# A change to a kernel

A Trainium2 kernel in raw Bass. Each change is traced through the code before it is run; then its result is given, and at the end why.

## The inputs

The reference program's inputs, by name, type and shape:

~~~text
x: float32 [1250, 768]
src: int32 [20000]
dst: int32 [20000]
edge_type_3: int32 [20000]
L0_gnn_W_fc: float32 [64, 64]
L0_gnn_attn_l: float32 [12, 64]
L0_gnn_attn_r: float32 [12, 64]
L0_gnn_W_res: float32 [64, 64]
L0_ffn_router_w: float32 [8, 768]
L0_ffn_w1: float32 [8, 768, 384]
L0_ffn_b1: float32 [8, 384]
L0_ffn_w2: float32 [8, 384, 768]
L0_ffn_b2: float32 [8, 768]
L1_gnn_W1: float32 [3, 768, 768]
L1_gnn_q1: float32 [768, 4]
L1_gnn_k1: float32 [768, 4]
L1_gnn_b1: float32 [768]
L1_gnn_W2: float32 [3, 768, 768]
L1_gnn_q2: float32 [768, 1]
L1_gnn_k2: float32 [768, 1]
L1_gnn_b2: float32 [768]
L1_ffn_g1: float32 [768]
L1_ffn_b1: float32 [768]
L1_ffn_g2: float32 [768]
L1_ffn_b2: float32 [768]
L1_ffn_Wr: float32 [768]
L1_ffn_br: float32 []
L1_ffn_Wq: float32 [768, 768]
L1_ffn_bq: float32 [768]
L1_ffn_Wk: float32 [768, 768]
L1_ffn_bk: float32 [768]
L1_ffn_Wv: float32 [768, 768]
L1_ffn_bv: float32 [768]
L1_ffn_Wo: float32 [768, 768]
L1_ffn_bo: float32 [768]
L1_ffn_Wm: float32 [768, 768]
L1_ffn_bm: float32 [768]
L1_ffn_W1: float32 [768, 384]
L1_ffn_bf1: float32 [384]
L1_ffn_W2: float32 [384, 768]
L1_ffn_bf2: float32 [768]
~~~

## The kernel

This version passes the check below. Parts that the changes do not touch are left out, as marked.

~~~python
from contextlib import ExitStack
import numpy as np
import concourse.bass as bass
from concourse import mybir
F32 = mybir.dt.float32
BF16 = mybir.dt.bfloat16
U16 = mybir.dt.uint16
I32 = mybir.dt.int32
FR = mybir.dt.float32r
ALU = mybir.AluOpType
ACT = mybir.ActivationFunctionType
AX_X = mybir.AxisListType.X
N = 1250
D = 768
E = 20000
R = 3
TP = 125
NT = N // TP
P = 128
ET = E // TP
EH = ET // 2
KEYS = R * N
KT = KEYS // TP
# ... lines 24 to 27 left out
SPLIT = ((0, 112), (112, TP))
# ... lines 29 to 38 left out
    def sb(self, name, shape, dt=F32, side="left"):
        return self.ctx.enter_context(self.nc.sbuf_tensor(name, shape, dt, side=side))
    def ps(self, name, shape):
        return self.ctx.enter_context(self.nc.psum_tensor(name, shape, F32))
    def sem(self, name):
        handle = self.nc.alloc_semaphore(name, self.g.semaphore_ids[self.g.semaphores_used])
        self.g.semaphores_used += 1
        self.g.semaphores_live += 1
        self.ctx.callback(self.give_back, handle)
        return handle
# ... lines 49 to 53 left out
    def sems(self, name, n):
        return [self.sem(f"{name}{i}") for i in range(n)]
# ... lines 56 to 58 left out
    return bass.AP(tensor=ap.tensor, offset=offset, ap=[[0, partitions], [1, width]])
def chain(engine, sem):
    count = [0]
    def link(instruction):
        count[0] += 1
        instruction.then_inc(sem, 1)
        engine.wait_ge(sem, count[0])
# ... lines 66 to 81 left out
        self.counts = [s.sb(f"counts{i}", [TP, NT, 3 * TP], U16, side="right") for i in range(2)]
# ... lines 83 to 91 left out
        sb, sem = s.sb, s.sem
# ... lines 93 to 96 left out
        span = sb("span", [EH, 4], F32)
        span_diag = sb("span_diag", [EH, 4, EH], F32)
        ones = sb("count_ones", [EH, KT], F32)
# ... lines 100 to 114 left out
        far, counts, far_out, counts_out = stores.far, stores.counts, stores.far_out, stores.counts_out
# ... lines 116 to 123 left out
        v_chain = sem("v_chain")
# ... lines 125 to 360 left out
        last = pe.transpose(out[c // 3][:, (c % 3) * TP:(c % 3 + 1) * TP], rows[:, t, c * 128:(c + 1) * 128],
                            g.ident[0:TP, 0:TP])
    last.then_inc(tiled, 1)
def normalize(g, tag, src, dst, dstT, gamma=None, beta=None, eps=1e-5, beside=None, stats=None, ahead=None, stored=None):
# ... lines 365 to 374 left out
        v_chain, inv_done, root_done = s.sem(f"{tag}_chain"), s.sem(f"{tag}_inv_done"), s.sem(f"{tag}_root_done")
# ... lines 376 to 465 left out
        offset = s.sb("zn_offset", [TP, NT])
        affine = s.sb("zn_affine", [P, 2, D])
        banks = [[s.ps(f"zn_turn{i}{j}", [128, 512]) for j in range(2)] for i in range(2)]
        v_chain, inv_done, root_done = s.sem("zn_chain"), s.sem("zn_inv_done"), s.sem("zn_root_done")
# ... lines 470 to 531 left out
        last = dve.bn_stats(g.row_stats[:, t, i, :], rows[:, t, i * 384:(i + 1) * 384])
    return last
def project_gat(g, hT, w_fc, w_res, attn_l, attn_r, ft, res, ks, qd):
    H, DH = 12, 64
# ... lines 536 to 538 left out
        pair = s.sb("gat_pair", [128, 2, 128])
# ... lines 540 to 551 left out
        counts = [s.sb(f"gat_counts{i}", [TP, KEYS], U16) for i in range(3)]
        counts_in, summed, v_chain = s.sems("gat_counts_in", 3), s.sem("gat_summed"), s.sem("gat_vc")
# ... lines 554 to 646 left out
def greatest(g, tag, heads, group, row, mask_of, ks, qd, ks_low, shifted, score_of=None, beside=None,
             junk=None):
    CH = ks.shape[2]
    rels = CH // heads
# ... lines 651 to 653 left out
    with ExitStack() as ctx:
# ... lines 655 to 662 left out
        low = s.sb(f"{tag}_low", [CH, 1])
# ... lines 664 to 675 left out
        junked, v_chain, low_scaled = s.sem(f"{tag}_junked"), s.sem(f"{tag}_vc"), s.sem(f"{tag}_low_scaled")
# ... lines 677 to 744 left out
        def _(sp):
# ... lines 746 to 749 left out
            def load_rows(n):
                if n >= RB:
                    sp.wait_ge(junked, (n - RB + 1) * NT * group)
                src = bass.AP(tensor=g.rows_dram.tensor, offset=n * group * N, ap=[[0, P], [N, group], [1, N]])
                sp.dma_start(row[n % RB], src).then_inc(row_in[n % RB], 16)
# ... lines 755 to 779 left out
        def _(dve):
# ... lines 781 to 820 left out
            for r in range(rels):
                at = slice(r * heads, (r + 1) * heads)
# ... lines 823 to 826 left out
class RelationWeights:
    def __init__(self, s, g, layers, weights):
# ... lines 829 to 834 left out
        self.qk_in, self.chunk_in = s.sem("relw_qk_in"), s.sems("relw_chunk_in", 2)
        self.turned, self.copied, self.made = s.sem("relw_turned"), s.sem("relw_copied"), s.sem("relw_made")
        self.taken = s.sem("relw_taken")
        self.steps = [(n, r, c) for n in range(len(layers)) for r in range(R) for c in range(KC)]
# ... lines 839 to 851 left out
    def tensor(self, pe):
        pe.wait_ge(self.qk_in, 32 * len(self.layers))
        for i in range(len(self.steps) + 1):
# ... lines 855 to 862 left out
            if i >= 1:
                n, r, c = self.steps[i - 1]
                H2 = 2 * self.weights[n].shape[4]
                at = (r * KC + c) * H2
# ... lines 867 to 874 left out
    def scalar(self, act):
        for i in range(len(self.steps)):
# ... lines 877 to 883 left out
            if (i + 1) % (R * KC) == 0:
                n = i // (R * KC)
                H = self.weights[n].shape[4]
                act.wait_ge(self.made, i + 1)
                for r in range(R):
                    at = r * KC * 2 * H
# ... lines 890 to 894 left out
class RelationValues:
    def __init__(self, s, g, tag, hT, w, b, bias):
        self.g, self.hT, self.w, self.b, self.bias = g, hT, w, b, bias
# ... lines 898 to 901 left out
        self.w_in, self.made, self.out = s.sems(f"{tag}_w_in", 2), s.sem(f"{tag}_made"), s.sem(f"{tag}_taken")
        self.sent = s.sems(f"{tag}_sent", 3)
# ... lines 904 to 906 left out
    def load(self, act):
        self.load_w(act, 0)
        self.load_w(act, 1)
        act.dma_start(self.bias[:, :], rows_of(self.b, P, 0, D)).then_inc(self.bias_in, 16)
# ... lines 911 to 929 left out
    def scalar(self, act):
# ... lines 931 to 935 left out
        for n in range(R * NT):
            r, t = divmod(n, NT)
            act.wait_ge(self.made, n + 1)
            if t == NT - 1 and r + 2 < R:
# ... lines 940 to 948 left out
            if n == R * NT - 4:
                self.keep_late(act)
        send(R * NT - 1)
        for i in range(3):
            act.wait_ge(self.sent[i], R * NT // 3 * 16)
class WideRelationValues:
    HALF = D // 2
    def __init__(self, s, g, tag, parts, w, b, bias, stage):
        self.g, self.parts, self.w, self.b, self.bias, self.stage = g, parts, w, b, bias, stage
        self.raw = [s.sb(f"{tag}_raw{i}", [128, KC, self.HALF]) for i in range(2)]
        self.w_parts = [[s.sb(f"{tag}_w{i}{j}", [128, KC, self.HALF], FR) for j in range(2)] for i in range(2)]
        self.out_ps = [s.ps(f"{tag}_out{i}", [TP, 512]) for i in range(4)]
        self.bias_in, self.bias_added = s.sem(f"{tag}_bias_in"), s.sem(f"{tag}_bias_added")
        self.raw_in, self.high, self.low = s.sems(f"{tag}_raw_in", 2), s.sem(f"{tag}_high"), s.sem(f"{tag}_low")
        self.made, self.out = s.sem(f"{tag}_made"), s.sem(f"{tag}_out_taken")
        self.sent, self.ends_set = s.sems(f"{tag}_sent", 4), s.sem(f"{tag}_ends_set")
        self.halves = [(r, a) for r in range(R) for a in range(2)]
    def load_half(self, act, k):
        r, a = self.halves[k]
        act.dma_start(self.raw[k % 2][:, :, :], self.w[r, :, a * self.HALF:(a + 1) * self.HALF]
                      .rearrange("(c p) f -> p c f", p=128)).then_inc(self.raw_in[k % 2], 16)
    def load(self, act):
        self.load_half(act, 0)
        self.load_half(act, 1)
        act.dma_start(self.bias[:, :], rows_of(self.b, P, 0, D)).then_inc(self.bias_in, 16)
    def pool(self, pool):
# ... lines 975 to 977 left out
        for k in range(len(self.halves)):
            pool.wait_ge(self.high, k + 1)
            pool.tensor_tensor(self.w_parts[k % 2][1][:, :, :], self.raw[k % 2][:, :, :],
                               self.w_parts[k % 2][0][:, :, :].bitcast(F32), op=ALU.subtract).then_inc(self.low, 1)
            if k == 1:
                pool.wait_ge(self.bias_in, 16)
                for t in range(NT):
                    x_t = self.g.x[:, t, :]
                    pool.tensor_tensor(x_t, x_t, self.bias[0:TP, :], op=ALU.add).then_inc(self.bias_added, 1)
        pool.wait_ge(self.bias_added, NT)
    def tensor(self, pe):
        for n in range(len(self.halves) * NT):
            k, t = divmod(n, NT)
            if t == 0:
                pe.wait_ge(self.high, k + 1)
                pe.wait_ge(self.low, k + 1)
# ... lines 994 to 997 left out
            for c in range(KC):
                last = three(pe, self.out_ps[n % 4][:, 0:self.HALF], [x[:, c, t, 0:TP] for x in self.parts],
                             [x[:, c, :] for x in self.w_parts[k % 2]], c == 0, c == KC - 1)
            last.then_inc(self.made, 1)
    def scalar(self, act):
        def make_high(k):
# ... lines 1004 to 1006 left out
            act.activation(self.w_parts[k % 2][0][:, :, :], self.raw[k % 2][:, :, :], ACT.Copy).then_inc(self.high, 1)
        def send(n):
# ... lines 1009 to 1011 left out
            act.dma_start(self.g.values_dram[r, t, :, a * self.HALF:(a + 1) * self.HALF],
                          self.stage[n % 4]).then_inc(self.sent[n % 4], 16)
        steps = len(self.halves) * NT
        make_high(0)
        for n in range(steps):
            k, t = divmod(n, NT)
            if t == 1 and k + 1 < len(self.halves):
                make_high(k + 1)
            if t == 5 and k + 2 < len(self.halves):
                act.wait_ge(self.high, k + 1)
                act.wait_ge(self.low, k + 1)
                self.load_half(act, k + 2)
            act.wait_ge(self.made, n + 1)
            if n < 4:
                act.wait_ge(self.ends_set, n + 1)
            else:
                act.wait_ge(self.sent[n % 4], n // 4 * 16)
            act.activation(self.stage[n % 4][0:TP, :], self.out_ps[n % 4][:, 0:self.HALF], ACT.Copy).then_inc(self.out, 1)
            if n >= 1:
                send(n - 1)
            if n == steps - 8:
                self.keep_late(act)
        send(steps - 1)
# ... lines 1035 to 1199 stand in the diff
    WIDTH = ft.shape[3]
    DV = WIDTH - 1
    pieces = [(0, 512), (512, 1024), (1024, N)]
    steps = [(h, t) for h in range(H) for t in range(NT)]
    COPY, TURN, TAKE = 3, 5, 7
    HALF = NT // 2
    with ExitStack() as ctx:
        s = Scope(g, ctx)
        rows_all = [s.sb(f"{tag}_rows{i}", [P, 2, N]) for i in range(2)]
        rows = [x[0:TP, :, :] for x in rows_all]
        shiftedT = rows[1][0:2 * H, 0, :]
        masks = g.far_u[:, :, :].rearrange("p t n -> p (t n)").bitcast(F32)
        high = [masks[:, i * N:(i + 1) * N] for i in range(NT // 2)]
        lowb = [s.sb(f"{tag}_lowb{i}", [TP, N])[:, :] for i in range(4)]
        HB, LB = len(high), len(lowb)
        sumsT = s.sb(f"{tag}_sumsT", [WIDTH, N])
        recip = s.sb(f"{tag}_recip", [TP, NT])
        shares = s.sb(f"{tag}_shares", [TP, NT, DV])
        acc = [s.ps(f"{tag}_acc{i}", [128, 3, 512]) for i in range(2)]
        back = s.ps(f"{tag}_back", [TP, 2, 512])
        turned, copied, rows_out = s.sem(f"{tag}_turned"), s.sem(f"{tag}_copied"), s.sem(f"{tag}_rows_out")
        rows_in = s.sems(f"{tag}_rows_in", 2)
        exp_done, max_done, wts_done = s.sem(f"{tag}_exp"), s.sem(f"{tag}_max"), s.sem(f"{tag}_wts_done")
        multiplied, sums_out, sums_turned = s.sem(f"{tag}_multiplied"), s.sem(f"{tag}_sums_out"), s.sem(f"{tag}_sums_turned")
        taken, v_chain = s.sem(f"{tag}_taken"), s.sem(f"{tag}_vc")
# ... lines 1225 to 1229 left out
        wts = high
        @block.tensor
        def _(pe):
            for t in range(NT):
                last = pe.transpose(acc[1][0:2 * H, t // 4, (t % 4) * TP:(t % 4 + 1) * TP],
                                    shifted[:, t, :, :].rearrange("p a c -> p (a c)"), g.ident[0:TP, 0:TP])
            last.then_inc(turned, 1)
            pe.wait_ge(copied, 2)
            def turn_sums(h):
# ... lines 1239 to 1241 left out
                for d in range(NT):
                    last = pe.transpose(back[:, d // HALF, (d % HALF) * WIDTH:(d % HALF + 1) * WIDTH],
                                        sumsT[:, d * TP:(d + 1) * TP], g.ident[0:WIDTH, 0:WIDTH])
                last.then_inc(sums_turned, 1)
            for i, (h, t) in enumerate(steps):
                if t == 0 and h >= 2:
                    pe.wait_ge(sums_out, h - 1)
                pe.wait_ge(wts_done, i + 1)
                for b, (c0, c1) in enumerate(pieces):
                    last = pe.matmul(acc[h % 2][0:WIDTH, b, 0:c1 - c0], ft[:, t, h, :], wts[i % HB][:, c0:c1],
# ... lines 1252 to 1257 left out
        def _(act):
            act.wait_ge(turned, 1)
            act.activation(shiftedT[:, 0:8 * TP].rearrange("p (a b) -> p a b", a=2), acc[1][0:2 * H, 0:2, 0:4 * TP],
                           ACT.Copy).then_inc(copied, 1)
            act.activation(shiftedT[:, 8 * TP:N], acc[1][0:2 * H, 2, 0:2 * TP], ACT.Copy).then_inc(copied, 1)
            def copy_sums(h):
# ... lines 1264 to 1266 left out
                act.activation(sumsT[:, :], acc[h % 2][0:WIDTH, :, :].rearrange("p a b -> p (a b)")[:, 0:N],
                               ACT.Copy).then_inc(sums_out, 1)
            for i, (h, t) in enumerate(steps):
                if t == 0:
                    act.wait_ge(rows_in[h % 2], h // 2 * 16 + 16)
                if i >= HB:
                    act.wait_ge(multiplied, i - HB + 1)
                if i >= LB:
                    act.wait_ge(max_done, i - LB + 1)
                act.activation(high[i % HB], rows[h % 2][:, 0, :], ACT.Exp, bias=ks[:, t, h:h + 1])
                act.activation(lowb[i % LB], rows[h % 2][:, 1, :], ACT.Exp,
                               bias=ks_low[:, t, h:h + 1]).then_inc(exp_done, 1)
# ... lines 1279 to 1282 left out
        def _(dve):
            link = chain(dve, v_chain)
            def larger(i):
                dve.wait_ge(exp_done, i + 1)
                dve.tensor_tensor(high[i % HB], high[i % HB], lowb[i % LB],
                                  op=ALU.max).then_inc(max_done, 1)
            def take_out(h):
                dve.wait_ge(sums_turned, h + 1)
                by_tile = back[:, :, 0:HALF * WIDTH].rearrange("p a (d w) -> p a d w", w=WIDTH)
                link(dve.tensor_scalar(recip[:, :].rearrange("p (a d) -> p a d", a=2), by_tile[:, :, :, DV], 1e-16, None,
                                       op0=ALU.add))
                link(dve.reciprocal(recip[:, :], recip[:, :]))
                link(dve.tensor_tensor(shares[:, :, :].rearrange("p (a d) w -> p a d w", a=2), by_tile[:, :, :, 0:DV],
                                       recip[:, :].rearrange("p (a d) -> p a d", a=2).unsqueeze(3)
                                       .to_broadcast([TP, 2, HALF, DV]), op=ALU.mult))
                at = slice(h * DV, (h + 1) * DV)
                dve.tensor_tensor(res[:, :, at], res[:, :, at], shares[:, :, :], op=ALU.add).then_inc(taken, 1)
            larger(0)
            for i, (h, t) in enumerate(steps):
# ... lines 1302 to 1304 left out
                dve.scalar_tensor_tensor(out=wts[i % HB], in0=high[i % HB], scalar=1.0,
                                         in1=g.counts_u[:, t, :], op0=ALU.min, op1=ALU.mult).then_inc(wts_done, 1)
# ... lines 1307 to 1311 left out
        def _(sp):
# ... lines 1313 to 1315 left out
            for h in range(H):
                if h >= 2:
                    sp.wait_ge(exp_done, (h - 1) * NT)
                src = bass.AP(tensor=g.rows_dram.tensor, offset=h * N, ap=[[0, P], [H * N, 2], [1, N]])
                sp.dma_start(rows_all[h % 2][:, :, :], src).then_inc(rows_in[h % 2], 16)
# ... lines 1321 to 1328 left out
def attend_wide(g, tag, ks, ks_low, shifted, room, finish):
    CH = ks.shape[2]
    SPAN = 4
    units = [(d, min(d + SPAN, NT)) for d in range(0, NT, SPAN)]
    W = SPAN * TP
    COLS = D + 2
    pieces = [(0, 512), (512, COLS)]
    steps = [(u, r, t) for u in range(len(units)) for t in range(NT) for r in range(CH)]
    per_unit = NT * CH
    with ExitStack() as ctx:
        s = Scope(g, ctx)
        flat = room[:, :, :].rearrange("p t d -> p (t d)")
        rows_all = [flat[:, i * 2 * CH * W:(i + 1) * 2 * CH * W].rearrange("p (r i w) -> p r i w", r=CH, i=2)
                    for i in range(2)]
        rows = [x[0:TP, :, :, :] for x in rows_all]
        high = [s.sb(f"{tag}_high{i}", [TP, W]) for i in range(4)]
        lowb = [s.sb(f"{tag}_lowb{i}", [TP, W]) for i in range(3)]
        HB, LB, PB = len(high), len(lowb), 3
        wts = high
# ... lines 1348 to 1351 left out
        recip = s.sb(f"{tag}_recip", [TP, SPAN])
        counts_all = s.sb(f"{tag}_counts", [P, NT, KEYS], U16)
        counts = counts_all[0:TP, :, :]
        acc = s.ps(f"{tag}_acc", [TP, SPAN, 2, 512])
        rows_in, counts_in, value_in = s.sems(f"{tag}_rows_in", 2), s.sems(f"{tag}_counts_in", NT), s.sems(f"{tag}_value_in", 3)
        exp_done, max_done, wts_done = s.sem(f"{tag}_exp"), s.sem(f"{tag}_max"), s.sem(f"{tag}_wts_done")
        value_high, wts_high = s.sem(f"{tag}_value_high"), s.sem(f"{tag}_wts_high")
        value_low, wts_low = s.sem(f"{tag}_value_low"), s.sem(f"{tag}_wts_low")
        multiplied, acc_out, v_chain, ends = s.sem(f"{tag}_multiplied"), s.sem(f"{tag}_acc_out"), s.sem(f"{tag}_vc"), s.sem(f"{tag}_ends")
# ... lines 1361 to 1366 left out
        def load_counts(sp, i):
            u, t = i // per_unit, i % per_unit // R
            if i % R or u >= len(units):
                return
            k0, k1 = [units[u][0] * TP * R, units[u][1] * TP * R]
            for a, b in SPLIT:
                sp.dma_start(counts_all[a:b, t, k0:k1], g.counts_dram[a:b, t, k0:k1]).then_inc(counts_in[t], 16)
        @block.tensor
        def _(pe):
            for i, (u, r, t) in enumerate(steps):
                d0, d1 = units[u]
                first, final = i % per_unit == 0, i % per_unit == per_unit - 1
                if first and u >= 1:
                    pe.wait_ge(acc_out, u)
# ... lines 1381 to 1388 left out
        def _(act):
            act.wait_ge(ends, 3)
            def weigh(i):
                u, r, t = steps[i]
                w = (units[u][1] - units[u][0]) * TP
                if i % per_unit == 0:
                    act.wait_ge(rows_in[u % 2], u // 2 * 16 * CH + 16 * CH)
                if i >= HB:
                    act.wait_ge(wts_low, i - HB + 1)
                if i >= LB:
                    act.wait_ge(max_done, i - LB + 1)
                act.activation(high[i % HB][:, 0:w], rows[u % 2][:, r, 0, 0:w], ACT.Exp, bias=ks[:, t, r:r + 1])
                act.activation(lowb[i % LB][:, 0:w], rows[u % 2][:, r, 1, 0:w], ACT.Exp,
                               bias=ks_low[:, t, r:r + 1]).then_inc(exp_done, 1)
# ... lines 1403 to 1415 left out
        def _(dve):
            link = chain(dve, v_chain)
            def take_out(u):
                d0, d1 = units[u]
                dve.wait_ge(multiplied, (u + 1) * per_unit)
                c0 = pieces[1][0]
                link(dve.tensor_scalar(recip[:, 0:d1 - d0], acc[:, 0:d1 - d0, 1, D - c0], 1e-16, None, op0=ALU.add))
                link(dve.reciprocal(recip[:, 0:d1 - d0], recip[:, 0:d1 - d0]))
                for d in range(d1 - d0):
                    for b, (c0, c1) in enumerate(pieces):
                        c1 = min(c1, D)
                        last = finish(dve, 0, d0 + d, c0, c1, acc[:, d, b, 0:c1 - c0], recip[:, d:d + 1])
                last.then_inc(acc_out, 1)
                dve.wait_ge(acc_out, u + 1)
                for d in range(d0, d1):
                    last = row_stats(dve, g, g.x, d)
                last.then_inc(stats_done, 1)
            def weigh(i):
                u, r, t = steps[i]
                d0, d1 = units[u]
# ... lines 1436 to 1461 left out
        def _(sp):
            def load_rows(u):
                d0, d1 = units[u]
                w = (d1 - d0) * TP
                for r in range(CH):
                    src = bass.AP(tensor=g.shift_dram.tensor, offset=r * N + d0 * TP, ap=[[0, P], [CH * N, 2], [1, w]])
                    sp.dma_start(rows_all[u % 2][:, r, :, 0:w], src).then_inc(rows_in[u % 2], 16)
# ... lines 1469 to 1485 left out
def gat_layer(g, x, src, dst, etype, w_fc, w_res, attn_l, attn_r, layers, weights):
    nc = g.nc
    H, DH = 12, 64
# ... lines 1489 to 1493 left out
        ks = s.sb("gat_ks", [TP, NT, H])
        qd = s.sb("gat_qd", [TP, NT, H])
        ks_low = s.sb("gat_ks_low", [TP, NT, H])
        shifted = s.sb("gat_shifted", [TP, NT, 2, H])
# ... lines 1498 to 1520 left out
def scratch(g):
    nc = g.nc
    g.far_dram = nc.dram_tensor("far_dram", (KEYS + (P - TP) * R, N), BF16).ap()
    g.counts_dram = nc.dram_tensor("counts_dram", (TP, NT, KEYS), U16).ap()
    g.rows_dram = nc.dram_tensor("rows_dram", (24, N), F32).ap()
    g.shift_dram = nc.dram_tensor("shift_dram", (24, N), F32).ap()
# ... lines 1527 to 1531 left out
    g.values_dram = nc.dram_tensor("values_dram", (R, NT, P, D), F32).ap()
# ... lines 1533 to 1535 left out
        X, rows, F = w1.shape
# ... lines 1537 to 1545 left out
        at = slice(e % 2 * self.size, (e % 2 + 1) * self.size)
        return [x[:, at] for x in self.parts[n]]
    def split(self, pool, n, e, high_done, high_count, ready):
        high, low = self.parts_of(n, e)
# ... lines 1550 to 1559 left out
        self.rows = s.sb("logit_rows", [X, N])
        self.row_ps = s.ps("logit_row", [X, 3, 512])
        self.w_in, self.w_turned, self.w_copied = s.sem("logit_w_in"), s.sem("logit_w_turned"), s.sem("logit_w_copied")
        self.high, self.low = s.sem("logit_high"), s.sem("logit_low")
# ... lines 1564 to 1608 left out
    def finish(self, pe):
        X = self.X
        pe.wait_ge(self.rows_out, len(TOKENS))
        for t in range(NT):
            last = pe.transpose(self.logit_ps[0:TP, t * X:(t + 1) * X], self.rows[:, t * TP:(t + 1) * TP],
                                self.g.ident[0:X, 0:X])
        last.then_inc(self.made, 1)
        pe.wait_ge(self.made, 1)
# ... lines 1617 to 1622 left out
        before = s.sb("route_before", [TP, X, X])
        top = s.sb("route_top", [TP, NT])
        v_chain, before_done, shifted, exp_done = s.sem("route_vc"), s.sem("route_before_done"), s.sem("route_shifted"), s.sem("route_exp")
# ... lines 1626 to 1664 left out
    pe.matmul(out, still[0], moving[0], start=first, stop=False)
    pe.matmul(out, still[0], moving[1], start=False, stop=False)
    return pe.matmul(out, still[1], moving[0], start=False, stop=final)
# ... lines 1668 to 1674 left out
        ones = s.sb("slot_ones", [TP, TP])
        place = s.sb("slot_place", [TP, NT, X])
        total = s.sb("slot_total", [TP, NT + 1, X])
        steps = s.sb("slot_steps", [TP, X, NT])
# ... lines 1679 to 1685 left out
        after = s.sb("slot_after", [1, X - 1, SLOT_TILES])
# ... lines 1687 to 1689 left out
        ps = [s.ps(f"slot_ps{i}", [TP, 512]) for i in range(2)]
        bias_ps = [s.ps(f"slot_bias{i}", [TP, 2, 512]) for i in range(2)]
        made, counted, v_chain, placed, b2_in = (s.sem(f"slot_{x}") for x in ("made", "counted", "vc", "placed", "b2_in"))
# ... lines 1693 to 1787 left out
def experts(g, b1, expert_weights, table):
    X, F = b1.shape
    FC = F // 128
    with ExitStack() as ctx:
# ... lines 1792 to 1794 left out
        rows = [s.sb(f"moe_rows{u}", [P, D]) for u in range(2)]
# ... lines 1796 to 1804 left out
        rows_in, turned, high_out, low_out = s.sems("moe_rows_in", 2), s.sem("moe_turned"), s.sem("moe_high_out"), s.sem("moe_low_out")
# ... lines 1806 to 1836 left out
        def _(pe):
# ... lines 1838 to 1871 left out
            final = pe.snap(last_pair(pe))
# ... lines 1873 to 1893 left out
        def _(dve):
# ... lines 1895 to 1915 left out
            def take_out(i, u):
                dve.wait_ge(down_done, i * 2 + (u + 1))
                dve.wait_ge(sent[u], i * 16 + 16)
                dve.tensor_copy(out_sb[u][:, :].rearrange("p (a b) -> p a b", a=2), wide_ps[u][0:P, :, 0:384]
                                ).then_inc(taken, 1)
            final = dve.snap(last_pair(dve))
# ... lines 1922 to 1940 left out
        def _(act):
            def load_rows(i, u):
                act.dma_start(rows[u][:, :], g.sorted_dram[bass.ds((i * 2 + u) * P, P), :]).then_inc(rows_in[u], 16)
# ... lines 1944 to 1946 left out
            def send(i, u):
                act.wait_ge(taken, i * 2 + (u + 3))
                act.dma_start(g.slot_dram[bass.ds((i * 2 + u) * P, P), :], out_sb[u][:, :]).then_inc(sent[u], 16)
            for u in range(2):
                act.dma_start(rows[u][:, :], g.sorted_dram[u * P:(u + 1) * P, :]).then_inc(rows_in[u], 16)
# ... lines 1952 to 1955 left out
            final = act.snap(last_pair(act))
            for u in range(2):
                act.wait_ge(turned, u + 1)
                act.dma_start(rows[u][:, :], g.sorted_dram[(u + 2) * P:(u + 3) * P, :]).then_inc(rows_in[u], 16)
# ... lines 1960 to 1971 left out
            for u in range(2):
                act.wait_ge(sent[u], final * 16 + 32)
                act.wait_ge(rows_in[u], final * 16 + 32)
            act.nop().then_inc(all_sent, 1)
def combine(g, slots, gates):
    with ExitStack() as ctx:
        s = Scope(g, ctx)
        rows = [s.sb(f"comb_rows{i}", [TP, D]) for i in range(6)]
        stats_done = s.sem("comb_stats")
        rows_in, added = [s.software_sem(f"comb_rows_in{i}") for i in range(6)], s.sem("comb_added")
        block = s.block()
        steps = [(c, t) for c in range(2) for t in range(NT)]
        @block.gpsimd
        def _(pool):
            for i, (c, t) in enumerate(steps):
                if i >= 6:
                    pool.wait_ge(added, i - 5)
                pool.indirect_dma_start(out=rows[i % 6][:, :], out_offset=None, in_=g.slot_dram,
                                        in_offset=bass.IndirectOffsetOnAxis(ap=slots[:, t, c:c + 1], axis=0)
                                        ).then_inc(rows_in[i % 6], 16)
        @block.vector
        def _(dve):
            for i, (c, t) in enumerate(steps):
                dve.wait_ge(rows_in[i % 6], i // 6 * 16 + 16)
                if c:
                    dve.wait_ge(added, i - NT + 1)
                dve.scalar_tensor_tensor(out=g.x[:, t, :], in0=rows[i % 6][:, :], scalar=gates[:, t, c:c + 1],
                                         in1=g.x[:, t, :], op0=ALU.mult, op1=ALU.add).then_inc(added, 1)
# ... lines 2000 to 2002 left out
            dve.wait_ge(added, len(steps))
# ... lines 2004 to 2029 left out
def far_tile(g, r, t):
    return bass.AP(tensor=g.far_dram.tensor, offset=r * N + t * TP * R * N, ap=[[R * N, P], [1, N]])
# ... lines 2032 to 2066 left out
def rgat_layers(g, w1, b1, w2, b2, weights):
    with ExitStack() as ctx:
# ... lines 2069 to 2071 left out
        for layer, (tag, w) in enumerate((("rg1", w1), ("rg2", w2))):
            H = weights[layer].shape[4]
            with ExitStack() as inner:
                si = Scope(g, inner)
                ks = si.sb(f"{tag}_ks", [TP, NT, R * H])
                qd = si.sb(f"{tag}_qd", [TP, NT, R * H])
                ks_low = si.sb(f"{tag}_ks_low", [TP, NT, R * H])
                shifted = si.sb(f"{tag}_shifted", [TP, NT, 2, R * H])
                bias_all = si.sb(f"{tag}_bias", [P, D])
                bias = bias_all[0:TP, :]
                with ExitStack() as inmost:
                    sm = Scope(g, inmost)
                    free = h_all[:, :, :].rearrange("p t d -> p (t d)")
                    if layer == 0:
# ... lines 2086 to 2089 left out
                        greatest(g, tag, H, H, row, lambda r, t: far_tile(g, r, t), ks, qd, ks_low, shifted,
                                 (lambda c, a, b: [hT[:, c, a * TP:b * TP]], weights[layer]),
                                 lambda sc: RelationValues(sc, g, tag, hT, w, b1, bias_all))
                    else:
                        parts = [sm.sb(f"{tag}_hT{j}", [128, KC, NT, TP + 1], FR) for j in range(2)]
                        turn_in_parts(g, h, parts)
                        row = [free[:, j * N:(j + 1) * N] for j in range(2)]
                        junk = [free[0:TP, (2 + j) * N:(3 + j) * N] for j in range(2)]
                        stage = [free[:, 4 * N + j * D // 2:4 * N + (j + 1) * D // 2] for j in range(4)]
                        greatest(g, tag, H, H, [x.unsqueeze(1) for x in row], lambda r, t: far_tile(g, r, t),
                                 ks, qd, ks_low, shifted,
                                 (lambda c, a, b: [x[:, c, a:b, :].rearrange("p t n -> p (t n)") for x in parts], weights[layer]),
                                 lambda sc: WideRelationValues(sc, g, tag, parts, w, b2, bias_all, stage), junk)
                def finish(dve, hd, d, c0, c1, sums, recip):
                    width = D // H
                    at = slice(hd * width + c0, hd * width + c1)
                    out, plus = (h[:, d, at], bias[:, at]) if layer == 0 else (g.x[:, d, at], g.x[:, d, at])
# ... lines 2107 to 2113 stand in the diff
QT = PICKED // 2
HEADS = 12
DH = D // HEADS
class KeyWeights:
    def __init__(self, s, wk, w_sb):
        self.wk, self.w_sb, self.w_in = wk, w_sb, s.sem("pick_wk_in")
    def load(self, sp):
        sp.dma_start(self.w_sb[:, :, :], self.wk.rearrange("(c p) f -> p c f", p=128)).then_inc(self.w_in, 16)
def pick_tokens(g, n, nT, wr, br, wk_in, bk, wm, keep, picks, picksT, picked_nT, score_rows, kT, w_sb):
    with ExitStack() as ctx:
        s = Scope(g, ctx)
        free_all = g.x_all[:, :, :].rearrange("p t d -> p (t d)")
        free = free_all[0:TP, :]
        srow, node, tie, less = (free[:, i * N:(i + 1) * N] for i in range(4))
        wr_rows = free[:, 4 * N:4 * N + D]
        junk = free[:, 4 * N + D:4 * N + 3 * D].rearrange("p (a d) -> p a d", a=2)
        b_cols = s.sb("pick_bk", [128, KC])
# ... lines 2131 to 2135 left out
        ones = s.sb("pick_ones", [TP, TP])
        total = s.sb("pick_total", [TP, 1])
        ps = s.ps("pick_ps", [128, 512])
# ... lines 2139 to 2147 left out
        weighed, ranked, v_chain, dots, copied = (
# ... lines 2149 to 2169 left out
        def _(pool):
# ... lines 2171 to 2174 left out
            pool.memset(ones[:, :], 1.0).then_inc(ready, 1)
            pool.memset(score_rows[:, :], 1.0).then_inc(rows_ready, 1)
        @block.scalar
        def _(act):
            def take_key(i):
# ... lines 2180 to 2182 left out
                act.activation(kT[:, f, a:b], key_ps[i % 2][:, 0:b - a], ACT.Identity,
                               bias=b_cols[:, f:f + 1]).then_inc(key_out, 1)
# ... lines 2185 to 2189 left out
            act.activation(score[:, :], score[:, :], ACT.Sigmoid, bias=br_col[:, 0:1]).then_inc(scored, 1)
# ... lines 2191 to 2202 left out
        def _(pe):
# ... lines 2204 to 2218 left out
            pe.matmul(ps[0:TP, 128:128 + NT], ones[:, :], score[:, :], start=True, stop=True).then_inc(turned, 1)
# ... lines 2220 to 2239 left out
        def _(dve):
# ... lines 2241 to 2253 left out
            dve.tensor_scalar(picks[:, :, PICKED:j1], score[:, :].unsqueeze(2), total[:, 0:1], None,
                              op0=ALU.mult).then_inc(weighed, 1)
# ... lines 2256 to 2268 left out
def mix_and_project(g, z, nT, picked_nT, score_rows, keep, bm, wv, wq, bq, v, qT, w_sb):
    with ExitStack() as ctx:
# ... lines 2271 to 2275 left out
        ps = [s.ps(f"mix_ps{i}", [128, 2, 512]) for i in range(3)]
        w_in, w_used, small_in, row_made, row_out = s.sems("mix_w_in", 2), s.sem("mix_w_used"), s.sem("mix_small"), s.sem("mix_row_made"), s.sem("mix_row_out")
# ... lines 2278 to 2290 left out
        def _(pe):
# ... lines 2292 to 2298 left out
            for i, (kind, at) in enumerate(jobs):
# ... lines 2300 to 2305 left out
                if kind in ("mix", "value"):
                    rows = slice(at * TP, (at + 1) * TP)
# ... lines 2308 to 2339 left out
def attend_picked(g, z, kT, v, qT, picksT, bv, wo, bo):
    SCALE = DH ** -0.5
    units = [(q, h) for q in range(2) for h in range(HEADS)]
    with ExitStack() as ctx:
# ... lines 2344 to 2352 left out
        ones = s.sb("att_ones", [1, QT])
# ... lines 2354 to 2359 left out
        scored, topped, exp_done, scaled, turned, turned_out = (
            s.sem(f"att_{x}") for x in ("scored", "topped", "exp", "scaled", "turned", "turned_out"))
        ctx_made, ctx_out, v_chain, out_made, out_taken, spread, added = (
# ... lines 2363 to 2374 left out
        def _(pe):
            def scores(i):
                q, h = units[i]
                at = slice(h % 2 * DH, h % 2 * DH + DH)
# ... lines 2379 to 2480 left out
            def exponential(i):
                act.wait_ge(topped, i + 1)
                if i >= 2:
                    act.wait_ge(turned, 2 * (i - 1))
                act.activation(probs[i % 2][:, :], flat[i % 2][:, 0:N], ACT.Exp, bias=top[:, i:i + 1], scale=SCALE,
                               accum_out=total[:, i:i + 1]).then_inc(exp_done, 1)
# ... lines 2487 to 2496 left out
class FeedWeights:
    def __init__(self, s, g, w1, b1, w2, b2):
        self.g, self.sources = g, (w1, b1, w2, b2)
        F = w1.shape[1]
# ... lines 2501 to 2520 left out
        ones = s.sb("ff_ones", [1, TP])
# ... lines 2522 to 2619 left out
    first = min(i for i in free if all(k in free for k in range(i, i + total)))
# ... lines 2621 to 2656 left out
~~~

## The check

Each version is built for the chip and then run in the instruction-level simulator with its race detector on. The run must end, and the outputs must be finite and agree with the reference within bounds. A version can fail by a data race, a semaphore race, a deadlock, NaN or inf, wrong values, a read of memory that it has not written, or a refusal by the build. The simulator fills memory that was never written with NaN and refuses most reads of bytes that still belong to an earlier tile. The race detector takes semaphore waits and drains, with what follows from them, as order. Queue order serves between TensorE's matmuls and transposes, except in the row-tile case below; on another engine it does not order a compute instruction's write after an earlier compute instruction's read, whatever the distance. It also counts as data races, when nothing orders them, two engines on one PSUM bank and 32-partition quadrant, reads included; two matmuls from different row tiles of one tiling mode into one bank and quadrant; and two Pool instructions in which different Q7 cores both read or both write the same 16 partitions, the cores being counted from each operand's start partition. A wait on an engine's compute instruction covers its earlier compute instructions. Most reads of SBUF or PSUM bytes last written under another tensor's name are refused, padding included.

## Change 1, to the kernel above

~~~diff
--- before.py
+++ after.py
@@ -1035,165 +1035,167 @@
         for i in range(4):
             act.wait_ge(self.sent[i], len(range(i, steps, 4)) * 16)
 COUNTS_AHEAD = 6
-def attend(g, tag, heads, width, span, ks, ks_low, shifted, finish, h_out):
+def attend(g, tag, heads, width, ks, ks_low, shifted, finish, h_out):
     CH = ks.shape[2]
     rels = CH // heads
-    units = [(h, d) for h in range(heads) for d in range(0, NT, span)]
-    per_bank = 512 // (width + 1)
-    nbanks = -(-span // per_bank)
-    W = span * TP
-    steps = [(u, r, t) for u in range(len(units)) for t in range(NT) for r in range(rels)]
-    per_unit = NT * rels
-    EXP_AT, ELU_AT = 8, 12
+    BANKS, PAIRS, HALF = 8, NT // 2, NT // 2
+    steps = [(h, t, r) for h in range(heads) for t in range(NT) for r in range(rels)]
+    per_head = NT * rels
+    TAKE_AT, EXP_AT, ELU_AT = 1, (4, 6), (6, 9)
     with ExitStack() as ctx:
         s = Scope(g, ctx)
-        rows_all = [s.sb(f"{tag}_rows{i}", [P, rels, 2, W]) for i in range(2)]
+        rows_all = [s.sb(f"{tag}_rows{i}", [P, rels, 2, N]) for i in range(2)]
         rows = [x[0:TP, :, :, :] for x in rows_all]
-        high = [s.sb(f"{tag}_high{i}", [TP, W]) for i in range(5)]
-        lowb = [s.sb(f"{tag}_lowb{i}", [TP, W]) for i in range(4)]
-        HB, LB = len(high), len(lowb)
+        high = [s.sb(f"{tag}_high{i}", [TP, N]) for i in range(4)]
+        lowb = [s.sb(f"{tag}_lowb{i}", [TP, N]) for i in range(3)]
+        HB, LB, VB, CB = len(high), len(lowb), 4, 3
         wts = high
-        recip = s.sb(f"{tag}_recip", [TP, 2, span])
-        stream_all = [s.sb(f"{tag}_values{i}", [P, width + 1]) for i in range(4)]
+        recip = s.sb(f"{tag}_recip", [TP, 2, BANKS, 2])
+        stream_all = [s.sb(f"{tag}_values{i}", [P, width + 1]) for i in range(VB)]
         stream = [x[0:TP, :] for x in stream_all]
-        acc = [s.ps(f"{tag}_acc{i}", [TP, nbanks, 512]) for i in range(2)]
-        rows_in = s.sems(f"{tag}_rows_in", 2)
+        below = s.sb(f"{tag}_below", [TP, HALF, width])
+        counts_all = [s.sb(f"{tag}_counts{i}", [P, KEYS], U16) for i in range(CB)]
+        acc = s.ps(f"{tag}_acc", [TP, BANKS, 512])
+        rows_in = [s.sems(f"{tag}_rows_in{i}", rels) for i in range(2)]
         exp_done, max_done, wts_done, wts_used = (s.sem(f"{tag}_{n}") for n in ("exp", "max", "wts", "wts_used"))
-        value_in, acc_out = s.sems(f"{tag}_value_in", 4), s.sem(f"{tag}_acc_out")
-        v_chain, ones = s.sem(f"{tag}_vc2"), s.sem(f"{tag}_ones")
-        counts_all = s.sb(f"{tag}_counts", [P, NT, KEYS], U16)
-        counts = counts_all[0:TP, :, :]
-        counts_in = s.sems(f"{tag}_counts_in", NT)
-        below = s.sb(f"{tag}_below", [TP, span, width])
+        value_in, counts_in = s.sems(f"{tag}_value_in", VB), s.sems(f"{tag}_counts_in", CB)
+        pairs_out, v_chain, ones = s.sem(f"{tag}_pairs_out"), s.sem(f"{tag}_vc2"), s.sem(f"{tag}_ones")
         below_exp, below_done, elu_done = s.sem(f"{tag}_below_exp"), s.sem(f"{tag}_below_done"), s.sem(f"{tag}_elu_done")
         block = s.block()
-        def counts_of(r, t, at, w):
-            return counts[:, t, :].rearrange("p (d r) -> p r d", r=R)[:, r, at:at + w]
-        def tile_of(u, d):
-            o = (d % per_bank) * (width + 1)
-            return acc[u % 2][:, d // per_bank, o:o + width + 1]
-        def outputs(u):
-            h, d0 = units[u]
-            return h_out[:, d0:min(d0 + span, NT), h * width:(h + 1) * width]
-        def load_counts(sp, i):
-            u, t = i // per_unit, i % per_unit // R
-            if i % R or u >= -(-NT // span):
-                return
-            k0, k1 = [units[u][1] * TP * R, min(units[u][1] + span, NT) * TP * R]
-            for a, b in SPLIT:
-                sp.dma_start(counts_all[a:b, t, k0:k1], g.counts_dram[a:b, t, k0:k1]).then_inc(counts_in[t], 16)
+        def counts_of(i):
+            h, t, r = steps[i]
+            return counts_all[(i // rels) % CB][0:TP, :].rearrange("p (s r) -> p r s", r=R)[:, r, :]
+        def bank_of(h, pair):
+            return (PAIRS * h + pair) % BANKS
+        def tile_of(h, d):
+            o = (d % 2) * (width + 1)
+            return acc[:, bank_of(h, d // 2), o:o + width + 1]
+        def outputs(h, half):
+            return h_out[:, half * HALF:(half + 1) * HALF, h * width:(h + 1) * width]
         @block.tensor
         def _(pe):
-            for i, (u, r, t) in enumerate(steps):
-                h, d0 = units[u]
-                n_tiles = min(span, NT - d0)
-                first, final = i % per_unit == 0, i % per_unit == per_unit - 1
-                if first and u >= 2:
-                    pe.wait_ge(acc_out, u - 1)
-                pe.wait_ge(value_in[i % 4], i // 4 * 16 + 16)
-                if i == 0:
-                    pe.wait_ge(ones, 4)
+            pe.wait_ge(ones, VB)
+            for i, (h, t, r) in enumerate(steps):
+                first, final = i % per_head == 0, i % per_head == per_head - 1
+                pe.wait_ge(value_in[i % VB], i // VB * 16 + 16)
                 pe.wait_ge(wts_done, i + 1)
-                for d in range(n_tiles):
-                    last = pe.matmul(tile_of(u, d), wts[i % HB][:, d * TP:(d + 1) * TP], stream[i % 4][:, :],
-                                     start=first and d % per_bank == 0, stop=final, skip_group_check=True)
+                for d in range(NT):
+                    before = PAIRS * h + d // 2 - BANKS
+                    if first and d % 2 == 0 and before >= 0:
+                        pe.wait_ge(pairs_out, before + 1)
+                    last = pe.matmul(tile_of(h, d), wts[i % HB][:, d * TP:(d + 1) * TP], stream[i % VB][:, :],
+                                     start=first and d % 2 == 0, stop=final, skip_group_check=True)
                 last.then_inc(wts_used, 1)
         @block.scalar
         def _(act):
-            def exponential(u):
-                act.wait_ge(acc_out, u + 1)
-                if u:
-                    act.wait_ge(elu_done, u)
-                act.activation(below[:, 0:min(span, NT - units[u][1]), :], outputs(u), ACT.Exp).then_inc(below_exp, 1)
-            for i, (u, r, t) in enumerate(steps):
-                h, d0 = units[u]
-                w = min(span, NT - d0) * TP
+            def exponential(h, half):
+                act.wait_ge(pairs_out, PAIRS * (h + 1))
+                if 2 * h + half:
+                    act.wait_ge(elu_done, 2 * h + half)
+                act.activation(below[:, :, :], outputs(h, half), ACT.Exp).then_inc(below_exp, 1)
+            for i, (h, t, r) in enumerate(steps):
                 c = r * heads + h
-                if u and i % per_unit == EXP_AT:
-                    exponential(u - 1)
-                if i % per_unit == 0:
-                    act.wait_ge(rows_in[u % 2], u // 2 * 16 * rels + 16 * rels)
+                if h and i % per_head in EXP_AT:
+                    exponential(h - 1, EXP_AT.index(i % per_head))
+                if t == 0:
+                    act.wait_ge(rows_in[h % 2][r], h // 2 * 16 + 16)
                 if i >= HB:
                     act.wait_ge(wts_used, i - HB + 1)
                 if i >= LB:
                     act.wait_ge(max_done, i - LB + 1)
-                act.activation(high[i % HB][:, 0:w], rows[u % 2][:, r, 0, 0:w], ACT.Exp, bias=ks[:, t, c:c + 1])
-                act.activation(lowb[i % LB][:, 0:w], rows[u % 2][:, r, 1, 0:w], ACT.Exp,
+                act.activation(high[i % HB][:, :], rows[h % 2][:, r, 0, :], ACT.Exp, bias=ks[:, t, c:c + 1])
+                act.activation(lowb[i % LB][:, :], rows[h % 2][:, r, 1, :], ACT.Exp,
                                bias=ks_low[:, t, c:c + 1]).then_inc(exp_done, 1)
-            exponential(len(units) - 1)
-        def elu(dve, u):
-            low = below[:, 0:min(span, NT - units[u][1]), :]
-            dve.wait_ge(below_exp, u + 1)
-            dve.tensor_scalar(low, low, 1.0, -1.0, op0=ALU.min, op1=ALU.add).then_inc(below_done, 1)
-            dve.wait_ge(below_done, u + 1)
-            dve.scalar_tensor_tensor(out=outputs(u), in0=outputs(u), scalar=0.0, in1=low, op0=ALU.max,
-                                     op1=ALU.add).then_inc(elu_done, 1)
-        def take_out(dve, link, u):
-            h, d0 = units[u]
-            n_tiles = min(span, NT - d0)
-            dve.wait_ge(wts_used, (u + 1) * per_unit)
-            for d in range(n_tiles):
-                last = dve.tensor_scalar(recip[:, u % 2, d:d + 1], tile_of(u, d)[:, width:width + 1], 1e-16, None,
-                                         op0=ALU.add)
-            link(last)
-            link(dve.reciprocal(recip[:, u % 2, 0:n_tiles], recip[:, u % 2, 0:n_tiles]))
-            for d in range(n_tiles):
-                last = finish(dve, h, d0 + d, 0, width, tile_of(u, d)[:, 0:width], recip[:, u % 2, d:d + 1])
-            last.then_inc(acc_out, 1)
+            for half in range(2):
+                exponential(heads - 1, half)
         @block.vector
         def _(dve):
             link = chain(dve, v_chain)
+            def take_out(h):
+                dve.wait_ge(wts_used, (h + 1) * per_head)
+                b0 = bank_of(h, 0)
+                ends = [(b0, min(b0 + PAIRS, BANKS))] + ([(0, b0 + PAIRS - BANKS)] if b0 + PAIRS > BANKS else [])
+                inverse = recip[:, h % 2, :, :]
+                for k, (a, b) in enumerate(ends):
+                    last = dve.tensor_scalar(inverse[:, a:b, :], acc[:, a:b, width:2 * (width + 1):width + 1], 1e-16, None,
+                                             op0=ALU.add)
+                link(last)
+                for k, (a, b) in enumerate(ends):
+                    last = dve.reciprocal(inverse[:, a:b, :], inverse[:, a:b, :])
+                link(last)
+                for d in range(NT):
+                    bank = bank_of(h, d // 2)
+                    last = finish(dve, h, d, 0, width, tile_of(h, d)[:, 0:width], inverse[:, bank, d % 2:d % 2 + 1])
+                    if d % 2:
+                        last.then_inc(pairs_out, 1)
+            def elu(h, half):
+                k = 2 * h + half + 1
+                dve.wait_ge(below_exp, k)
+                dve.tensor_scalar(below[:, :, :], below[:, :, :], 1.0, -1.0, op0=ALU.min, op1=ALU.add
+                                  ).then_inc(below_done, 1)
+                dve.wait_ge(below_done, k)
+                dve.scalar_tensor_tensor(out=outputs(h, half), in0=outputs(h, half), scalar=0.0, in1=below[:, :, :],
+                                         op0=ALU.max, op1=ALU.add).then_inc(elu_done, 1)
             def larger(i):
-                u, r, t = steps[i]
-                w = min(span, NT - units[u][1]) * TP
                 dve.wait_ge(exp_done, i + 1)
-                dve.tensor_tensor(high[i % HB][:, 0:w], high[i % HB][:, 0:w], lowb[i % LB][:, 0:w],
+                dve.tensor_tensor(high[i % HB][:, :], high[i % HB][:, :], lowb[i % LB][:, :],
                                   op=ALU.max).then_inc(max_done, 1)
             larger(0)
-            for i, (u, r, t) in enumerate(steps):
-                h, d0 = units[u]
-                if r == 0 and u * span < NT:
-                    dve.wait_ge(counts_in[t], 32 * u + 32)
-                w = min(span, NT - d0) * TP
+            for i, (h, t, r) in enumerate(steps):
                 if i + 1 < len(steps):
                     larger(i + 1)
+                if r == 0:
+                    n = i // rels
+                    dve.wait_ge(counts_in[n % CB], n // CB * 32 + 32)
                 dve.wait_ge(max_done, i + 1)
-                dve.scalar_tensor_tensor(out=wts[i % HB][:, 0:w], in0=high[i % HB][:, 0:w], scalar=1.0,
-                                         in1=counts_of(r, t, d0 * TP, w), op0=ALU.min,
-                                         op1=ALU.mult).then_inc(wts_done, 1)
-                if i % per_unit == 2 and u >= 1:
-                    take_out(dve, link, u - 1)
-                if i % per_unit == ELU_AT and u >= 1:
-                    elu(dve, u - 1)
-            take_out(dve, link, len(units) - 1)
-            elu(dve, len(units) - 1)
-            dve.wait_ge(elu_done, len(units))
+                dve.scalar_tensor_tensor(out=wts[i % HB][:, :], in0=high[i % HB][:, :], scalar=1.0,
+                                         in1=counts_of(i), op0=ALU.min, op1=ALU.mult).then_inc(wts_done, 1)
+                if h and i % per_head == TAKE_AT:
+                    take_out(h - 1)
+                if h and i % per_head in ELU_AT:
+                    elu(h - 1, ELU_AT.index(i % per_head))
+            take_out(heads - 1)
+            for half in range(2):
+                elu(heads - 1, half)
+            dve.wait_ge(elu_done, 2 * heads)
         @block.sync
         def _(sp):
-            def load_rows(u):
-                h, d0 = units[u]
-                w = min(span, NT - d0) * TP
-                for r in range(rels):
-                    src = bass.AP(tensor=g.shift_dram.tensor, offset=(r * heads + h) * N + d0 * TP,
-                                  ap=[[0, P], [CH * N, 2], [1, w]])
-                    sp.dma_start(rows_all[u % 2][:, r, :, 0:w], src).then_inc(rows_in[u % 2], 16)
-            load_rows(0)
-            for i, (u, r, t) in enumerate(steps):
-                if i == per_unit // 3:
-                    load_rows(1)
-                load_counts(sp, i + COUNTS_AHEAD if i >= 3 else R * i)
-                if i >= 4:
-                    sp.wait_ge(wts_used, i - 3)
-                h, d0 = units[u]
-                sp.dma_start(stream_all[i % 4][:, 0:width],
-                             g.values_dram[r, t, :, h * width:(h + 1) * width]
-                             ).then_inc(value_in[i % 4], 16)
-                if i % per_unit == 4 and u >= 1 and u + 1 < len(units):
-                    sp.wait_ge(exp_done, u * per_unit)
-                    load_rows(u + 1)
+            def load_rows(h, r):
+                src = bass.AP(tensor=g.shift_dram.tensor, offset=(r * heads + h) * N, ap=[[0, P], [CH * N, 2], [1, N]])
+                sp.dma_start(rows_all[h % 2][:, r, :, :], src).then_inc(rows_in[h % 2][r], 16)
+            def load_counts(n):
+                if n >= CB:
+                    sp.wait_ge(wts_done, (n - CB + 1) * rels)
+                for a, b in SPLIT:
+                    sp.dma_start(counts_all[n % CB][a:b, :], g.counts_dram[a:b, n % NT, :]
+                                 ).then_inc(counts_in[n % CB], 16)
+            def load_values(i):
+                h, t, r = steps[i]
+                if i >= VB:
+                    sp.wait_ge(wts_used, i - VB + 1)
+                sp.dma_start(stream_all[i % VB][:, 0:width], g.values_dram[r, t, :, h * width:(h + 1) * width]
+                             ).then_inc(value_in[i % VB], 16)
+            load_rows(0, 0)
+            load_counts(0)
+            load_values(0)
+            for r in range(1, rels):
+                load_rows(0, r)
+                load_values(r)
+            for i, (h, t, r) in enumerate(steps):
+                n = i // rels
+                if r == 0 and n + 1 < len(steps) // rels and n < CB - 1:
+                    load_counts(n + 1)
+                if i >= rels:
+                    load_values(i)
+                if r == 1 and n >= 1 and n + CB - 1 < len(steps) // rels:
+                    load_counts(n + CB - 1)
+                if i % per_head >= 6 and i % per_head < 6 + rels and h + 1 < heads:
+                    if h:
+                        sp.wait_ge(exp_done, h * per_head)
+                    load_rows(h + 1, i % per_head - 6)
         @block.gpsimd
         def _(pool):
-            for i in range(4):
+            for i in range(VB):
                 pool.memset(stream[i][:, width:width + 1], 1.0).then_inc(ones, 1)
 def attend_narrow(g, tag, ks, ks_low, shifted, ft, res):
     H = ks.shape[2]
@@ -2107,7 +2109,7 @@
                     return dve.scalar_tensor_tensor(out=out, in0=sums, scalar=recip, in1=plus,
                                                     op0=ALU.mult, op1=ALU.add)
                 if H > 1:
-                    attend(g, tag + "a", H, D // H, 5, ks, ks_low, shifted, finish, h)
+                    attend(g, tag + "a", H, D // H, ks, ks_low, shifted, finish, h)
                 else:
                     attend_wide(g, tag + "a", ks, ks_low, shifted, h_all, finish)
 PICKED = max(1, int(round(0.15 * N)))
~~~

### Trace

1. Hunks in order.
 - The signature drops `span`. `units`, `W` and `nbanks` go. `steps` becomes (h, t, r), with `per_head = NT * rels`, `TAKE_AT = 1`, `EXP_AT = (4, 6)` and `ELU_AT = (6, 9)`.
 - Buffers: `rows_all` and `high`/`lowb` are N wide, with 4 and 3 slots. `counts_all` becomes 3 slots of [P, KEYS]. `recip` is reshaped, `below` stays 5 tiles, and `acc` becomes one tensor of 8 banks.
 - Semaphores: `rows_in` is per slot and relation, `counts_in` is per slot, and `pairs_out` replaces `acc_out`.
 - PE: bank rotation by `bank_of`, with a wait per pair.
 - ACT: `exponential(h, half)` is called at two steps of the next head.
 - DVE: `take_out(h)`, `elu(h, half)`, and a changed loop.
 - SP: `load_rows(h, r)`, `load_counts(n)`, `load_values(i)`.
 - Pool: memsets over `VB`. The call drops the argument 5.

2. Shapes. `rels = CH // heads` with `ks` of `R * H` columns gives rels = 3, so per_head = 30. `attend` is called only under `if H > 1`. `shift_dram` has 24 rows and `[CH * N, 2]` uses 2·CH of them, so CH ≤ 12 and H ≤ 4. The printed lines do not state H. For H = 4, width is 192 and two tiles take 386 of the 512 columns of a bank.

3. Space, at H = 4, per partition. Old: rows 30000, high 12500, lowb 10000, counts 75000. New: rows 2·3·2·1250·4 = 60000, high 20000, lowb 15000, counts 3·7500 = 22500. That is 127500 before and 117500 after, so the total shrinks. PSUM: 8 banks is the whole 16 KiB. Whether an outer scope holds a bank cannot be seen (lines 2069 to 2071 are left out), and no verdict rests on that.

4. PE banks. Global pair G = 5h + pair uses bank G % 8. Head 0 takes banks 0 to 4. Head 1 takes 5, 6, 7, 0, 1. For head 1, d = 6: `before` = 5 + 3 - 8 = 0, wait `pairs_out` ≥ 1. For d = 8: wait ≥ 2. `take_out(0)` increments after each odd d, in pair order, and every `recip` read of those banks comes earlier in the DVE queue. So is a bank rewritten while it is being read? No: `pe.wait_ge(pairs_out, before + 1)` closes it. While DVE reads 0 to 4, PE may write 5 to 7, which are other banks.

5. Accumulation. `start=first and d % 2 == 0` clears the bank's bits, and the odd tile then finds clear bits and overwrites at disjoint columns, which is the idiom the Trainium skill's PSUM page allows. Later matmuls of the head add. The slice `width:2 * (width + 1):width + 1` names columns 192 and 385, the two denominators. For h = 1, `ends` is (5, 8) and (0, 2), matching banks 5, 6, 7, 0, 1. Each reciprocal follows a `link`.

6. SP. Rows: `load_rows(1, r)` runs at i = 6, 7, 8 into an unused slot. `load_rows(2, r)` waits `exp_done` ≥ 30, which covers head 0's reads. ACT waits one semaphore per relation, 16 per load. Counts: n = 0, 1, 2 are loaded at the start, at i = 0 and at i = 3. n = 3 is loaded at i = 4 after `wts_done` ≥ 3. Both SPLIT pieces give 32 per use, and `n // CB * 32 + 32` matches. The next load into a slot follows its consumption, so two loads never share the count. Values: slot i % 4 waits `wts_used` ≥ i - 3.
 Can SP hold back something it waits for? At i = 4 it needs steps 0 to 2, whose values are already loaded. No block there.

7. The ones column. `pool.memset(stream[i][:, width:width + 1], 1.0)` is disjoint from the DMA's columns 0:width, and `pe.wait_ge(ones, VB)` comes before the first matmul. The counts view strides by 3 along dim 1 and reads rows 0 to 124, all of them written by SPLIT.

8. `take_out` timing, head 1. DVE calls `take_out(0)` at i = 31, after `larger(32)`, which needs `exp_done` ≥ 33. ACT step 32 waits `wts_used` ≥ 29 and `max_done` ≥ 30. Both come from earlier work. `take_out(0)` itself waits `wts_used` ≥ 30, which head 0's matmuls give. PE, held at step 30 on `pairs_out`, is then released. No cycle here.

9. First exponential. ACT at i = 34 calls `exponential(0, 0)`, which waits `pairs_out` ≥ 5. That comes from `take_out(0)` at DVE i = 31, which needs only ACT step 32. `2 * h + half` is 0, so there is no `elu_done` wait. `below_exp` becomes 1. ACT runs steps 34 and 35, and `exp_done` reaches 36.

10. Second exponential. ACT at i = 36: 36 % 30 = 6 is in `EXP_AT`, index 1, so `exponential(0, 1)` runs before this step's activations. It waits `act.wait_ge(elu_done, 2 * h + half)`, that is `elu_done` ≥ 1. Who increments it? Only `elu`. The first call is at `i % per_head in ELU_AT`, i = 36, index 0, so `elu(0, 0)`.
 Can DVE get to that call? Loop trip i = 35 begins with `larger(i + 1)` = `larger(36)`, which does `dve.wait_ge(exp_done, 37)`. The 37th increment is attached to the `lowb` activation of ACT step 36. ACT has not issued it, because it stands at the top of that step waiting for `elu_done`. DVE stops in trip 35, and even trip 36 would first call `larger(37)`, needing `exp_done` ≥ 38.

11. Can the off-by-one be escaped? `larger` is called one step ahead in every trip, with the initial `larger(0)` before the loop. `exp_done` has no other source than ACT's step, and `elu_done` no other than DVE's `elu`. The removed code had `EXP_AT, ELU_AT = 8, 12` with one `below` use per unit: its `exponential` at step 8 waited for an `elu` issued in an earlier unit, so no such cycle existed. Here the half-1 exponential needs the half-0 elu of the same head, and the distance is negative: elu(0, 0) sits after exp step 37 while ACT wants it before step 36. ACT and DVE wait on each other on every schedule. PE, starved of `wts_done` ≥ 36, and SP, held on `wts_used`, stop behind them.

12. Does anything fail sooner? Up to step 35 the buffers checked are ordered: `high` by `wts_used`, `lowb` by `max_done`, `below` written once, banks by `pairs_out`, counts by `wts_done`. No misshaped operand was found. The forecast is a hang in layer 1 at step 36 of `attend`: ACT waits `elu_done` ≥ 1 and DVE waits `exp_done` ≥ 37. The cycle of waits does not depend on H beyond H > 1. No race or space fault found ranks ahead of it.

Verdict before the run: it deadlocks (chance of passing: 2 in 100).

### Result

The version deadlocked.

~~~text
DeadlockException: Deadlock detected!
simulate(): machine quiescent with 44 timeline(s) still parked — deadlock:
  core 0 I-11178: parked on SemWait { wait: SyncWait { sync_type: semaphore, id: 203, ant_name: Some("rg1a_wts"), wait_mode: sem_ge_imm, wait_value: Some(36), wait_reg: None }, receive_overhead_ns: 29 }
  core 0 I-12355: parked on SemWait { wait: SyncWait { sync_type: semaphore, id: 217, ant_name: Some("rg1a_elu_done"), wait_mode: sem_ge_imm, wait_value: Some(1), wait_reg: None }, receive_overhead_ns: 8 }
  core 0 I-12888: parked on SemWait { wait: SyncWait { sync_type: semaphore, id: 201, ant_name: Some("rg1a_exp"), wait_mode: sem_ge_imm, wait_value: Some(37), wait_reg: None }, receive_overhead_ns: 7 }
[cut]
~~~

## Trying a fix

Steps 10 and 11 found this: `rg1a_elu_done` stuck below 1 is ACT in `exponential(0, 1)`, `rg1a_exp` below 37 is DVE in `larger(36)`, and `rg1a_wts` below 36 is PE starved behind them. The second `EXP_AT` number must exceed 7.

~~~diff
--- before.py
+++ after.py
@@ -1042,5 +1042,5 @@
     steps = [(h, t, r) for h in range(heads) for t in range(NT) for r in range(rels)]
     per_head = NT * rels
-    TAKE_AT, EXP_AT, ELU_AT = 1, (4, 6), (6, 9)
+    TAKE_AT, EXP_AT, ELU_AT = 1, (4, 8), (6, 9)
     with ExitStack() as ctx:
         s = Scope(g, ctx)
~~~

`elu(0, 0)` in trip 36 follows `larger(37)`, which needs `exp_done` 38; ACT now issues step 37 before it waits at step 38. `elu(0, 1)` in trip 39 finds the second exponential already issued. Later heads keep the same distances, and the tail has no `larger`. No buffer or count changes. The remaining risk is a fault after step 36 that the hang hid; the recounted bank, counts and `recip` waits show none. Chance of passing: 90 in 100.

The patched version passed the check.

The run confirms the cure: both waits remain and ACT and DVE no longer wait in a ring; the patched version was not run on a chip. It gives up only the second exponential's place, two steps later.

"must exceed 7" holds only while `ELU_AT` begins at 6; a first `ELU_AT` number of 4 would also break the ring.

## Why change 1 failed

The rule comes from the code. ACT, stopped before step E of a head, has supplied E of that head's increments of `exp_done`. DVE reaches its call in trip e after e + 2 of them. So e + 2 ≤ E is required. The change had 6 + 2 > 6; before it, the awaited `elu` lay a unit back.

A chip would hang too: the Trainium skill's page on debugging hangs lists unsatisfiable semaphore waits as a cause.

The trace in hindsight. The forecast was right. Step 10 decided it, by setting `elu_done` ≥ 1 against `exp_done` ≥ 37, and step 11 confirmed that neither semaphore has another source.

Step 9 is false in "which needs only ACT step 32": `take_out(0)` also has `dve.wait_ge(wts_used, (h + 1) * per_head)`, that is 30, as step 8 had said. The outcome does not change, since head 0's matmuls supply it.

Step 11 is false in "SP, held on `wts_used`". At i = 37 `load_values(37)` needs `wts_used` ≥ 34, which PE can give, and then `load_counts(14)` waits for `wts_done` ≥ (14 - 3 + 1) * 3 = 36, while the count is 35. SP stops there, still behind the same cycle.

Step 3 left open whether an outer scope on left-out lines holds PSUM. The simulator ran the failing version and the patched version passed, so the build accepted the eight banks. The same pass, with the buffers and the `pairs_out` waits unedited, supports steps 4 to 7 under the check.

To carry over. When a change adds or moves a wait of one engine for a call on another, write down how many increments the waiting engine has supplied when it stops and how many the other engine's own waits, lookahead included, demand before it reaches the releasing call. The second number must not be larger than the first.
